# A change to a kernel

A Trainium2 kernel in raw Bass. Each change is traced through the code before it is run; then its result is given, and at the end why.

## The inputs

From the reference program:

~~~python
kernel_name = 'mk_decoder_postln_d1_seqx_r4_9a6dfa'
~~~

The reference program's inputs, by name, type and shape:

~~~text
x: float32 [16, 256, 512]
ctx_2048: float32 [16, 256, 512]
L0_attn_Wq: float32 [512, 512]
L0_attn_bq: float32 [512]
L0_attn_Bq: float32 [16, 512]
L0_attn_Aq: float32 [512, 16]
L0_attn_Wk: float32 [512, 512]
L0_attn_bk: float32 [512]
L0_attn_Bk: float32 [16, 512]
L0_attn_Ak: float32 [512, 16]
L0_attn_Wv: float32 [512, 512]
L0_attn_bv: float32 [512]
L0_attn_Bv: float32 [16, 512]
L0_attn_Av: float32 [512, 16]
L0_attn_Wo: float32 [512, 512]
L0_attn_bo: float32 [512]
L0_attn_Bo: float32 [16, 512]
L0_attn_Ao: float32 [512, 16]
L0_xattn_decay: float32 [1, 16, 1]
L0_ffn_w1: float32 [2048, 512]
L0_ffn_b1: float32 [2048]
L0_ffn_ln_g: float32 [2048]
L0_ffn_ln_b: float32 [2048]
L0_ffn_w2: float32 [512, 2048]
L0_ffn_b2: float32 [512]
~~~

## The kernel

This version passes the check below. Parts that the changes do not touch are left out, as marked.

~~~python
from contextlib import ExitStack
import numpy as np
import concourse.bass as bass
from concourse import mybir
F32 = mybir.dt.float32
F32R = mybir.dt.float32r
BF16 = mybir.dt.bfloat16
FP8 = mybir.dt.float8e4
ACT = mybir.ActivationFunctionType
ALU = mybir.AluOpType
AX_X = mybir.AxisListType.X
P = 128
NB = 16
T = 256
NT = T // P
D = 512
KC = D // P
HEADS = 16
HD = D // HEADS
GH = P // HD
NG = HEADS // GH
RANK = 16
LORA_SCALE = 8.0 / RANK
SM_SCALE = float(HD) ** -0.5
INNER = 2048
FC = INNER // P
FW = 512
NF = INNER // FW
EPS = 1e-5
QMAX = 127.0
SCAN_SCALE = 2.0 ** -48
SCAN_EPS = EPS * SCAN_SCALE * SCAN_SCALE
STATE_MAX = 1e16
VAR_LIMIT = float(np.finfo(np.float32).max) / D * SCAN_SCALE * SCAN_SCALE
ROUND = 12582912.0
NPART = 3
NROW = NPART * NPART
SHIFT_ROW = 3 * HD
STACK = SHIFT_ROW + 2
AHEAD = 3
def count(b, per_batch, k):
    return (b + AHEAD) * per_batch + k
def h_bank(n):
    return (6, 7, 7, 6)[n]
def decoder_kernel(nc, x, xT, ctxT, W, Bm, At, bq, bk, bv, bo, decay, w1T, b1, ln_g, ln_b, w2T, b2, out):
    stack_scratch = nc.dram_tensor("stack_scratch", (6, HD, GH, T), F32, kind="Internal").ap()
    b1_scratch = nc.dram_tensor("b1_scratch", (NPART, INNER), BF16, kind="Internal").ap()
    with ExitStack() as ctx:
        def sb(name, shape, dt):
            return ctx.enter_context(nc.sbuf_tensor(name, shape, dt))
# ... lines 51 to 55 left out
        b_tile = sb("b_tile", [P, INNER], F32)
# ... lines 57 to 83 left out
        rows = [sb(f"rows{i}", [P, NT, D], F32) for i in range(2)]
# ... lines 85 to 101 left out
        bank = [ctx.enter_context(nc.psum_tensor(f"bank{i}", [P, FW], F32)) for i in range(8)]
        sems = {}
        def sem(name):
            sems[name] = ctx.enter_context(nc.semaphore(name))
            return sems[name]
# ... lines 107 to 125 left out
        PE, AC, DV, PO, SP = "pe", "act", "dve", "pool", "sp"
        table = [
            (PE, "shifted_ready", 16), (PE, "scores_ready", 16), (PE, "qk_ready", 4), (PE, "v_ready", 2),
            (PE, "shiftT_ready", 4), (PE, "pv_ready", 4), (PE, "o_ready", 2), (PE, "rT_ready", 2),
            (PE, "xT_ready", 2), (PE, "f_ready", 8), (PE, "hT_ready", 4), (PE, "y_ready", 2),
            (AC, "probs_ready", 16), (AC, "v_stored", 2), (AC, "qk_hi", 8), (AC, "shiftT_stored", 4),
            (AC, "ctx_squared", 1), (AC, "x_squared", 2), (AC, "xqT_stored", 4), (AC, "silu_done", 8),
            (AC, "gelu_done", 2), (AC, "h_var", 2), (AC, "h_normed", 2), (AC, "z_squared", 2), (AC, "hqT_stored", 4),
            (DV, "qk_lo", 8), (DV, "max_done", 16), (DV, "shift_split", 8), (DV, "attn_done", 8),
            (DV, "scan_done", 5), (DV, "ln1", 8), (DV, "ln2", 10), (DV, "x_quant", 16), (DV, "z_quant", 18),
            (DV, "ln3", 8),
            (PO, "x_split", 2), (PO, "attn_split", 8), (PO, "res1", 2), (PO, "res2", 2), (PO, "rstd1", 4),
            (PO, "rstd2", 4), (PO, "rstd3", 4), (PO, "x_rms", 2), (PO, "h_stat", 8), (PO, "g_mul", 2),
            (PO, "z_rms", 4),
            (SP, "xT_loaded", 16), (SP, "x_loaded", 16), (SP, "ctx_loaded", 16), (SP, "scratch_written", 6 * 64),
            (SP, "out_stored", 32),
# ... lines 142 to 145 left out
        S = {n: sem(n) for _, n, _ in table}
        def start(eng, who):
            for w, n, k in table:
                if w == who:
                    eng.sem_inc(S[n], AHEAD * k)
        def wait(eng, name, b, k):
            eng.wait_ge(S[name], count(b, per[name], k))
        def wait_apart(eng, name, b, k):
            wait(eng, name, b, k)
            eng.sem_inc(waits_passed, 1)
        def alive(j, lag):
            return True if not isinstance(j, int) else 0 <= j - lag < NB
        def group_after(j, c, n):
            return j + (c + n) // NG, (c + n) % NG
        def exists(b):
            return not isinstance(b, int) or 0 <= b < NB
        def batches(eng, body):
            body(0, 0)
            body(1, 1)
            with eng.Fori(1, NB // 2 - 1) as i:
                body(2 * i, 0)
                body(2 * i + 1, 1)
            for j in range(NB - 2, NB + 2):
                body(j, j % 2)
        X_MAX, X_AX, X_INV, X_SC, X_MUL, X_DEQ, X_IDEQ, X_R1, X_R2, X_SS, X_MS, X_RMS = range(12)
        Z_MAX, Z_AX, Z_INV, Z_SC, Z_MUL, Z_DEQ, Z_RMS = range(7)
        H_SUM, H_NMEAN, H_VS, H_VE, H_RSTD, H_NB, H_ZSS, H_ZMS = range(8)
        def lora(m):
            t = (*rows, v_sb, ctx_sb)[m][0:RANK, :, :].rearrange("p a b -> p (a b)")
            return t[:, 0:D], t[:, D:2 * D]
        staged = {"q": h[0][:, :], "k": h[1][:, :], "v": probs[:, :, :, :].rearrange("p a b c -> p (a b c)"),
                  "o": h[0][:, :]}
        def flat(t):
            return t.rearrange("p a b -> p (a b)")
# ... lines 180 to 211 left out
            def ffn_chunk(n):
                src = w1T[:, n, :] if n < 4 else flat(w2T[:, 4 * (n - 4):4 * (n - 3), :])
                sp.dma_start(h[n % 2][:, :], src).then_inc(u_ffw[n % 2], 16)
            def write_parts(b, c):
                wait_apart(sp, "qk_lo", b, 2 * (c + 1))
                if not (isinstance(b, int) and (b, c) == (0, 0)):
                    sp.wait_ge(stacked, 32 * (NG * b + c))
                for slot, part in enumerate((0, 1, 1, 2, 2, 3)):
                    sp.dma_start(stack_scratch[slot].rearrange("p j t -> j p t"),
                                 qk_parts[:, part, :].bitcast(F32)).then_inc(S["scratch_written"], 16)
# ... lines 222 to 224 left out
            def body(j, par):
                for c in range(NG):
                    if c == 0 and exists(j + 1) and alive(j, 0):
                        wait_apart(sp, "x_split", j, 2)
                        sp.dma_start(xT_in[:, :, :], xT[j + 1]).then_inc(S["xT_loaded"], 16)
                    if isinstance(j, int) and j < 2:
                        for n in (2 * c, 2 * c + 1):
                            if j == 0 and n == 0:
                                sp.wait_ge(u_bo, 1)
                            elif j == 0 and n == 1:
                                sp.wait_ge(u_lo, 2)
                            elif j == 0 or n < 2:
                                sp.wait_ge(u_abs, n - 1 if j == 0 else 7 + n)
                            else:
                                sp.wait_ge(u_tern, n - 1)
                            ffn_chunk(n)
                    b, g = group_after(j, c, 2)
                    if exists(b) and alive(j, 0):
                        write_parts(b, g)
                    if c == 2 and alive(j, 0):
                        wait_apart(sp, "rT_ready", j - 1, 2)
                        sp.dma_start(ctx_sb[:, :, :], ctxT[j]).then_inc(S["ctx_loaded"], 16)
                    if c == 0 and alive(j, 1):
                        wait_apart(sp, "out_stored", j - 3, 32)
                        sp.dma_start(rows[1 - par][:, :, :],
                                     x[j - 1].rearrange("(q p) d -> p q d", p=P)).then_inc(S["x_loaded"], 16)
                    if c == 3 and alive(j, 2):
                        for q in range(NT):
                            wait_apart(sp, "ln3", j - 2, 4 * (q + 1))
                            sp.dma_start(out[j - 2, q * P:(q + 1) * P, :],
                                         rows[par][:, q, :]).then_inc(S["out_stored"], 16)
# ... lines 256 to 258 left out
        def _(po):
# ... lines 260 to 274 left out
            def x_split(b):
                wait(po, "xT_loaded", b, 16)
                wait(po, "qk_ready", b - 1, 4)
                wait_apart(po, "v_ready", b - 1, 2)
                po.tensor_scalar(flat(xT_hi[:, :, :]), flat(xT_in[:, :, :]), 1.0, 0.0, ALU.mult,
                                 ALU.add).then_inc(S["x_split"], 1)
                wait(po, "x_split", b, 1)
                po.tensor_tensor(flat(xT_lo[:, :, :]), flat(xT_in[:, :, :]), flat(xT_hi[:, :, :].bitcast(F32)),
                                 ALU.subtract).then_inc(S["x_split"], 1)
            def attn_split(b, c):
                wait_apart(po, "attn_done", b, 2 * (c + 1))
                if c == 0:
                    wait_apart(po, "o_ready", b - 1, 2)
                po.tensor_scalar(attn_hi[:, c, :], attn[:, :], 1.0, 0.0, ALU.mult,
                                 ALU.add).then_inc(S["attn_split"], 1)
                wait(po, "attn_split", b, 2 * c + 1)
                po.tensor_tensor(attn_lo[:, c, :], attn[:, :], attn_hi[:, c, :].bitcast(F32),
                                 ALU.subtract).then_inc(S["attn_split"], 1)
            def inverse_std(name, ln, b, q, k):
                wait_apart(po, f"ln{ln}", b, k)
                r = rstd[:, ln - 1, q, :]
                po.tensor_scalar(r[:, 0:1], mean_var[:, ln - 1, q, 1:2], 1.0,
                                 SCAN_EPS if ln == 2 else EPS, ALU.mult, ALU.add).then_inc(S[name], 1)
                wait(po, name, b, 2 * q + 1)
                po.tensor_tensor(r[:, 1:2], r[:, 0:1], neg_half[:, :], ALU.pow).then_inc(S[name], 1)
            def res1(b, par):
                wait(po, "x_loaded", b, 16)
                for q in range(NT):
                    po.tensor_tensor(rows[par][:, q, :], rows[par][:, q, :], bo_tile[:, :],
                                     ALU.add).then_inc(S["res1"], 1)
            def res2(b, par):
                wait(po, "x_squared", b, 2)
                for q in range(NT):
                    wait(po, "x_quant", b, 13 + 2 * q)
                    po.tensor_tensor(rows[par][:, q, :], rows[par][:, q, :], b2_tile[:, :],
                                     ALU.add).then_inc(S["res2"], 1)
            def x_rms(b):
                wait(po, "x_squared", b, 2)
                wait_apart(po, "x_quant", b - 1, 5)
                po.tensor_scalar(qx[:, X_MS, :], qx[:, X_SS, :], 1.0 / D, EPS, ALU.mult,
                                 ALU.add).then_inc(S["x_rms"], 1)
                wait(po, "x_rms", b, 1)
                for q in range(NT):
                    last = po.tensor_tensor(qx[:, X_RMS, q:q + 1], qx[:, X_MS, q:q + 1], neg_half[:, :], ALU.pow)
                last.then_inc(S["x_rms"], 1)
            def neg_mean(b, q):
                wait_apart(po, "gelu_done", b, q + 1)
                po.tensor_scalar(fs[:, q, H_NMEAN:H_NMEAN + 1], fs[:, q, H_SUM:H_SUM + 1], -1.0 / INNER, 0.0,
                                 ALU.mult, ALU.add).then_inc(S["h_stat"], 1)
            def h_rstd(b, q):
                f = fs[:, q, :]
                wait_apart(po, "h_var", b, q + 1)
                po.tensor_scalar(f[:, H_VE:H_VE + 1], f[:, H_VS:H_VS + 1], 1.0 / INNER, EPS, ALU.mult,
                                 ALU.add).then_inc(S["h_stat"], 1)
                wait(po, "h_stat", b, 3 + 3 * q)
                po.tensor_tensor(f[:, H_RSTD:H_RSTD + 1], f[:, H_VE:H_VE + 1], neg_half[:, :],
                                 ALU.pow).then_inc(S["h_stat"], 1)
                wait(po, "h_stat", b, 4 + 3 * q)
                po.tensor_tensor(f[:, H_NB:H_NB + 1], f[:, H_NMEAN:H_NMEAN + 1], f[:, H_RSTD:H_RSTD + 1],
                                 ALU.mult).then_inc(S["h_stat"], 1)
            def g_mul(b, q):
                wait(po, "h_normed", b, q + 1)
                po.tensor_tensor(h[q][:, :], h[q][:, :], g_tile[:, :], ALU.mult).then_inc(S["g_mul"], 1)
            def z_rms(b, q):
                f = fs[:, q, :]
                wait(po, "z_squared", b, q + 1)
                wait_apart(po, "z_quant", b - 1, 9 * q + 6)
                po.tensor_scalar(f[:, H_ZMS:H_ZMS + 1], f[:, H_ZSS:H_ZSS + 1], 1.0 / INNER, EPS, ALU.mult,
                                 ALU.add).then_inc(S["z_rms"], 1)
                wait(po, "z_rms", b, 2 * q + 1)
                po.tensor_tensor(fz[:, q, Z_RMS:Z_RMS + 1], f[:, H_ZMS:H_ZMS + 1], neg_half[:, :],
                                 ALU.pow).then_inc(S["z_rms"], 1)
            def stack(b, c):
                wait(po, "scratch_written", b, 96 * (c + 1))
                wait_apart(po, "shifted_ready", b, 4 * (c - 1))
                for a, dst in enumerate((q_stack, k_stack)):
                    po.dma_start(dst[c % 2][0:SHIFT_ROW, :, :],
                                 stack_scratch[3 * a:3 * a + 3].rearrange("s p j t -> (s p) j t")
                                 ).then_inc(stacked, 16)
            po.wait_ge(u_pool, 14)
            x_split(0)
            stack(0, 0)
            stack(0, 1)
            po.wait_ge(u_bo, 1)
            po.wait_ge(u_const, 16 * 12)
            def body(j, par):
                if alive(j, 2):
                    neg_mean(j - 2, 0)
                    neg_mean(j - 2, 1)
                    h_rstd(j - 2, 0)
                    h_rstd(j - 2, 1)
                if alive(j, 0):
                    stack(j, 2)
                if alive(j, 1):
                    res1(j - 1, 1 - par)
                if alive(j, 2):
                    g_mul(j - 2, 0)
                if alive(j, 0):
                    attn_split(j, 0)
                if alive(j, 1):
                    inverse_std("rstd1", 1, j - 1, 0, 3)
                    inverse_std("rstd1", 1, j - 1, 1, 6)
                if alive(j, 2):
                    g_mul(j - 2, 1)
                if alive(j, 0) and exists(j + 1):
                    x_split(j + 1)
                if alive(j, 1):
                    inverse_std("rstd2", 2, j - 1, 0, 3)
                    inverse_std("rstd2", 2, j - 1, 1, 6)
                if alive(j, 0):
                    stack(j, 3)
                if alive(j, 2):
                    z_rms(j - 2, 0)
                if alive(j, 0):
                    attn_split(j, 1)
                if alive(j, 1):
                    x_rms(j - 1)
                if alive(j, 1):
                    res2(j - 1, 1 - par)
                if alive(j, 0):
                    if exists(j + 1):
                        stack(j + 1, 0)
                    attn_split(j, 2)
                if alive(j, 2):
                    z_rms(j - 2, 1)
                    inverse_std("rstd3", 3, j - 2, 0, 3)
                if alive(j, 0):
                    if exists(j + 1):
                        stack(j + 1, 1)
                    attn_split(j, 3)
                if alive(j, 2):
                    inverse_std("rstd3", 3, j - 2, 1, 7)
            batches(po, body)
        @block.scalar
        def _(ac):
            start(ac, AC)
            for m, n in enumerate("qkvo"):
# ... lines 412 to 414 left out
            def probs_of(b, c, kt):
                for u in (2 * kt, 2 * kt + 1):
                    kt, pair = divmod(u, 2)
                    wait(ac, "shifted_ready", b, 4 * c + u + 1)
                    if u == 0:
                        wait(ac, "pv_ready", b, c)
                    ac.activation(probs[:, kt, 2 * pair:2 * pair + 2, :].rearrange("p a b -> p (a b)"),
                                  bank[2 + u % 2][:, :], ACT.Exp, scale=SM_SCALE).then_inc(S["probs_ready"], 1)
            def qk_hi(b, c):
                wait(ac, "qk_ready", b, c + 1)
                wait(ac, "scratch_written", b, 96 * c)
                for i in range(2):
                    ac.activation(qk_parts[:, 1 + i, :], bank[5][:, i * T:(i + 1) * T], ACT.Identity,
                                  bias=bias_qk[:, i, c:c + 1]).then_inc(S["qk_hi"], 1)
            def shiftT(b, c):
                wait(ac, "shiftT_ready", b, c + 1)
                for i in range(2):
                    last = ac.activation(q_stack[c % 2][SHIFT_ROW:STACK, 2 * i:2 * i + 2, :].rearrange("p a b -> p (a b)"),
                                         bank[i][0:2, :], ACT.Identity)
                last.then_inc(S["shiftT_stored"], 1)
            def v_store(b):
                wait(ac, "pv_ready", b - 1, 4)
                for q in range(NT):
                    wait(ac, "v_ready", b, q + 1)
                    ac.activation(v_sb[:, q, :], bank[6 + q][:, :], ACT.Identity).then_inc(S["v_stored"], 1)
            def ctx_square(b):
                wait(ac, "ctx_loaded", b, 16)
                ac.activation(flat(ctx_sb[:, :, :]), flat(ctx_sb[:, :, :]), ACT.Square,
                              scale=SCAN_SCALE ** 0.5).then_inc(S["ctx_squared"], 1)
            def x_square(b, par):
                for q in range(NT):
                    wait(ac, "ln2", b, 8 + 2 * q)
                    wait(ac, "x_rms", b - 1, 1)
                    wait(ac, "x_squared", b, q)
                    ac.activation(junk_x[:, :], rows[par][:, q, :], ACT.Square,
                                  accum_out=qx[:, X_SS, q:q + 1]).then_inc(S["x_squared"], 1)
            def xqT_store(b):
                for q in range(NT):
                    wait(ac, "xT_ready", b, q + 1)
                    wait(ac, "f_ready", b - 1, 8)
                    t = bank[6 + q][:, :].bitcast(BF16)
                    ac.activation(xqT[:, q, :, :].rearrange("p a b -> p (a b)"), t[:, 0:D],
                                  ACT.Identity).then_inc(S["xqT_stored"], 1)
                    ac.activation(invT[:, q, :], t[0:NROW, D:D + P], ACT.Identity).then_inc(S["xqT_stored"], 1)
            def silu(b, q):
                for n in range(NF):
                    u = NF * q + n
                    wait(ac, "f_ready", b, u + 1)
                    if n == 0:
                        wait(ac, "z_quant", b - 1, 9 * (q + 1))
                    ac.activation(h[q][:, n * FW:(n + 1) * FW], bank[6 + u % 2][:, :], ACT.Silu,
                                  scale=qx[:, X_DEQ, q:q + 1]).then_inc(S["silu_done"], 1)
            def gelu(b, q):
                wait(ac, "silu_done", b, NF * (q + 1))
                wait(ac, "h_stat", b - 1, q + 1)
                ac.activation(h[q][:, :], h[q][:, :], ACT.Gelu,
                              accum_out=fs[:, q, H_SUM:H_SUM + 1]).then_inc(S["gelu_done"], 1)
            def h_var(b, q):
                wait(ac, "h_stat", b, q + 1)
                if q == 0:
                    wait(ac, "z_squared", b - 1, 2)
                else:
                    wait(ac, "h_var", b, 1)
                ac.activation(junk[:, :], h[q][:, :], ACT.Square, bias=fs[:, q, H_NMEAN:H_NMEAN + 1],
                              accum_out=fs[:, q, H_VS:H_VS + 1]).then_inc(S["h_var"], 1)
            def h_norm(b, q):
                wait(ac, "h_stat", b, 5 + 3 * q)
                ac.activation(h[q][:, :], h[q][:, :], ACT.Identity, scale=fs[:, q, H_RSTD:H_RSTD + 1],
                              bias=fs[:, q, H_NB:H_NB + 1]).then_inc(S["h_normed"], 1)
            def z_square(b, q):
                wait(ac, "z_quant", b, 9 * q + 1)
                if q == 0:
                    wait(ac, "h_var", b, 2)
                else:
                    wait(ac, "z_squared", b, 1)
                ac.activation(junk[:, :], h[q][:, :], ACT.Square,
                              accum_out=fs[:, q, H_ZSS:H_ZSS + 1]).then_inc(S["z_squared"], 1)
            def hqT_store(b, q):
                wait(ac, "y_ready", b, q)
                for half in range(2):
                    n = 2 * q + half
                    wait(ac, "hT_ready", b, n + 1)
                    ac.activation(hqT[:, half * 8:half * 8 + 8, :].rearrange("p a b -> p (a b)"),
                                  bank[h_bank(n)][:, :].bitcast(BF16), ACT.Identity).then_inc(S["hqT_stored"], 1)
            def weight_sums(n):
                ac.wait_ge(u_ffw[n % 2], 16 * (n // 2 + 1))
                if n:
                    ac.wait_ge(u_abs, n)
                ac.activation(junk[:, :], h[n % 2][:, :], ACT.Abs, accum_out=w_abs[:, n:n + 1]).then_inc(u_abs, 1)
            qk_hi(0, 0)
            qk_hi(0, 1)
            def body(j, par):
                for c in range(NG):
                    if alive(j, 0):
                        shiftT(j, c)
                    if c == 3 and alive(j, 2):
                        z_square(j - 2, 1)
                    if c == 3 and alive(j, 0):
                        ctx_square(j)
                    b, g = group_after(j, c, 2)
                    if alive(j, 0) and exists(b):
                        qk_hi(b, g)
                    if alive(j, 0):
                        probs_of(j, c, 0)
                    if c == 0 and alive(j, 2):
                        h_var(j - 2, 0)
                        h_var(j - 2, 1)
                    if c == 1 and alive(j, 2):
                        z_square(j - 2, 0)
                    if c == 2 and alive(j, 1):
                        xqT_store(j - 1)
                    if c == 3 and alive(j, 2):
                        hqT_store(j - 2, 1)
                    if alive(j, 0):
                        probs_of(j, c, 1)
                    if c == 0 and alive(j, 0):
                        v_store(j)
                    if isinstance(j, int) and j == 0:
                        weight_sums(2 * c)
                        weight_sums(2 * c + 1)
                    if c == 0 and alive(j, 2):
                        h_norm(j - 2, 0)
                        h_norm(j - 2, 1)
                    if c == 1 and alive(j, 1):
                        x_square(j - 1, 1 - par)
                    if c == 2 and alive(j, 2):
                        hqT_store(j - 2, 0)
                    if c == 3 and alive(j, 1):
                        if isinstance(j, int) and j == 1:
                            ac.wait_ge(u_tern, 8)
                        silu(j - 1, 0)
                        silu(j - 1, 1)
                        gelu(j - 1, 0)
                        gelu(j - 1, 1)
            batches(ac, body)
        @block.vector
        def _(dv):
            start(dv, DV)
            for m, n in enumerate("qkvo"):
                dv.wait_ge(u_w[n], 16)
                dv.wait_ge(u_merge, m + 1)
                for kc in range(KC):
                    w = staged[n][:, kc * D:(kc + 1) * D]
                    dv.scalar_tensor_tensor(w, bank[4 * (m % 2) + kc][:, :], LORA_SCALE, w, ALU.mult,
                                            ALU.add).then_inc(u_merged, 1)
                dv.wait_ge(u_hi, m + 1)
                dv.tensor_tensor(flat(w_lo[n][:, :, :]), staged[n], flat(w_hi[n][:, :, :].bitcast(F32)),
                                 ALU.subtract).then_inc(u_lo, 1)
            dv.wait_ge(u_const, 16 * 12)
            dv.wait_ge(u_fold, 1)
            dv.tensor_tensor(bo_tile[:, :], bank[0][:, :], bo_tile[:, :], ALU.add).then_inc(u_bo, 1)
            b1_col, b1_r1, b1_r2 = (x_round[:, k * FC:(k + 1) * FC] for k in range(3))
            b1_p = [x_q[:, 0, k * FC:(k + 1) * FC] for k in range(3)]
# ... lines 568 to 576 left out
            def maxima(b, c, qt):
                for u in (2 * qt, 2 * qt + 1):
                    pair = u % 2
                    wait(dv, "scores_ready", b, 4 * c + u + 1)
                    dv.tensor_reduce(neg_max[:, qt, 2 * pair:2 * pair + 2],
                                     bank[u % 2][:, :].rearrange("p (a b) -> p a b", a=2), axis=AX_X, op=ALU.max,
                                     negate=True).then_inc(S["max_done"], 1)
            def shift_split(b, c):
                wait(dv, "max_done", b, 4 * (c + 1))
                wait(dv, "shiftT_ready", b, c)
                dv.tensor_copy(shift[:, :, 0, :], neg_max[:, :, :]).then_inc(S["shift_split"], 1)
                wait(dv, "shift_split", b, 2 * c + 1)
                dv.tensor_tensor(shift[:, :, 1, :], neg_max[:, :, :], shift[:, :, 0, :].bitcast(F32),
                                 ALU.subtract).then_inc(S["shift_split"], 1)
            def qk_lo(b, c):
                wait(dv, "qk_hi", b, 2 * (c + 1))
                for i in range(2):
                    dv.scalar_tensor_tensor(qk_parts[:, 3 * i, :], bank[5][:, i * T:(i + 1) * T],
                                            bias_qk[:, i, c:c + 1], qk_parts[:, 1 + i, :].bitcast(F32), ALU.add,
                                            ALU.subtract).then_inc(S["qk_lo"], 1)
            def attn_norm(b, c):
                wait(dv, "pv_ready", b, c + 1)
                wait(dv, "attn_done", b, 2 * c)
                wait(dv, "attn_split", b, 2 * c)
                dv.reciprocal(attn[:, :], bank[4][:, T:2 * T]).then_inc(S["attn_done"], 1)
                wait(dv, "attn_done", b, 2 * c + 1)
                dv.tensor_tensor(attn[:, :], bank[4][:, 0:T], attn[:, :], ALU.mult).then_inc(S["attn_done"], 1)
            def scan(b):
                wait(dv, "ctx_squared", b, 1)
                for c in range(KC):
                    dv.tensor_tensor_scan(ctx_sb[:, c, :], decay_col[:, c:c + 1].to_broadcast([P, T]),
                                          ctx_sb[:, c, :], 0.0, ALU.mult, ALU.add).then_inc(S["scan_done"], 1)
                wait(dv, "scan_done", b, KC)
                dv.tensor_scalar(flat(ctx_sb[:, :, :]), flat(ctx_sb[:, :, :]), STATE_MAX, -STATE_MAX, ALU.min,
                                 ALU.max).then_inc(S["scan_done"], 1)
            def statistics(ln, b, q, k, tile_rows):
                name = f"ln{ln}"
                wait(dv, name, b, k)
                dv.bn_stats(stats[:, ln - 1, q, :], tile_rows).then_inc(S[name], 1)
                wait_apart(dv, name, b, k + 1)
                dv.bn_aggr(mean_var[:, ln - 1, q, :], stats[:, ln - 1, q, :]).then_inc(S[name], 1)
            def normalise(ln, b, q, x_rows):
                r = rstd[:, ln - 1, q, 1:2]
                wait(dv, f"rstd{ln}", b, 2 * (q + 1))
                if ln == 2:
                    dv.scalar_tensor_tensor(r, mean_var[:, ln - 1, q, 1:2], VAR_LIMIT, r, ALU.is_le,
                                            ALU.mult).then_inc(S["ln2"], 1)
                    wait(dv, "ln2", b, 7 + 2 * q)
                dv.tensor_scalar(x_rows[:, q, :], x_rows[:, q, :], mean_var[:, ln - 1, q, 0:1], r, ALU.subtract,
                                 ALU.mult).then_inc(S[f"ln{ln}"], 1)
            def layernorm1(b, par):
                for q in range(NT):
                    wait(dv, "o_ready", b, q + 1)
                    wait(dv, "res1", b, q + 1)
                    dv.tensor_tensor(rows[par][:, q, :], bank[6 + q][:, :], rows[par][:, q, :],
                                     ALU.add).then_inc(S["ln1"], 1)
                    statistics(1, b, q, 3 * q + 1, rows[par][:, q, :])
                for q in range(NT):
                    normalise(1, b, q, rows[par])
            def layernorm2(b, par):
                for q in range(NT):
                    wait(dv, "rT_ready", b, q + 1)
                    wait(dv, "ln1", b, 7 + q)
                    dv.scalar_tensor_tensor(rows[par][:, q, :], bank[6 + q][:, :], SCAN_SCALE, rows[par][:, q, :],
                                            ALU.add, ALU.mult).then_inc(S["ln2"], 1)
                    statistics(2, b, q, 3 * q + 1, rows[par][:, q, :])
                for q in range(NT):
                    normalise(2, b, q, rows[par])
            def quantise_x(b, par):
                def f(k):
                    return qx[:, k, :]
                step = [0]
                def done(ins):
                    step[0] += 1
                    ins.then_inc(S["x_quant"], 1)
                    wait(dv, "x_quant", b, step[0])
                wait(dv, "ln2", b, 10)
                wait(dv, "silu_done", b - 1, 8)
                wait(dv, "xT_ready", b - 1, 2)
                done(dv.tensor_reduce(f(X_MAX), rows[par][:, :, :], axis=AX_X, op=ALU.max,
                                      apply_absolute_value=True))
                wait(dv, "x_rms", b, 2)
                done(dv.tensor_tensor(f(X_AX), f(X_MAX), f(X_RMS), ALU.mult))
                done(dv.tensor_scalar(f(X_INV), f(X_AX), 1e-5, 1.0 / QMAX, ALU.max, ALU.mult))
                done(dv.reciprocal(f(X_SC), f(X_INV)))
                done(dv.tensor_tensor(f(X_MUL), f(X_SC), f(X_RMS), ALU.mult))
                done(dv.tensor_scalar(f(X_DEQ), f(X_INV), w_mean[:, 0:1], None, ALU.mult))
                done(dv.reciprocal(f(X_IDEQ), f(X_DEQ)))
                left = f(X_IDEQ)
                for k in range(NPART):
                    part = inv_parts[:, :, NPART * k:NPART * (k + 1)]
                    done(dv.tensor_copy(part, left.unsqueeze(2).to_broadcast([P, NT, NPART])))
                    if k < NPART - 1:
                        rest = f((X_R1, X_R2)[k])
                        done(dv.tensor_tensor(rest, left, inv_parts[:, :, NPART * k], ALU.subtract))
                        left = rest
                for q in range(NT):
                    done(dv.tensor_scalar(x_round[:, :], rows[par][:, q, :], qx[:, X_MUL, q:q + 1], ROUND,
                                          ALU.mult, ALU.add))
                    done(dv.tensor_scalar(x_q[:, q, :], x_round[:, :], ROUND + QMAX, ROUND, ALU.min, ALU.subtract))
            def z_add(b, q):
                wait(dv, "g_mul", b, q + 1)
                dv.tensor_tensor(h[q][:, :], h[q][:, :], b_tile[:, :], ALU.add).then_inc(S["z_quant"], 1)
                wait(dv, "z_quant", b, 9 * q + 1)
                dv.tensor_reduce(fz[:, q, Z_MAX:Z_MAX + 1], h[q][:, :], axis=AX_X, op=ALU.max,
                                 apply_absolute_value=True).then_inc(S["z_quant"], 1)
            def quantise_z(b, q):
                def f(k):
                    return fz[:, q, k:k + 1]
                step = [9 * q + 2]
                def done(ins):
                    step[0] += 1
                    ins.then_inc(S["z_quant"], 1)
                    wait(dv, "z_quant", b, step[0])
                wait(dv, "z_quant", b, 9 * q + 2)
                wait(dv, "z_rms", b, 2 * (q + 1))
                done(dv.tensor_tensor(f(Z_AX), f(Z_MAX), f(Z_RMS), ALU.mult))
                done(dv.tensor_scalar(f(Z_INV), f(Z_AX), 1e-5, 1.0 / QMAX, ALU.max, ALU.mult))
                done(dv.reciprocal(f(Z_SC), f(Z_INV)))
                done(dv.tensor_tensor(f(Z_MUL), f(Z_SC), f(Z_RMS), ALU.mult))
                wait(dv, "ln3", b - 1, 4 * q + 1)
                done(dv.tensor_scalar(f(Z_DEQ), f(Z_INV), w_mean[:, 1:2], None, ALU.mult))
                wait(dv, "z_squared", b, q + 1)
                done(dv.tensor_scalar(h[q][:, :], h[q][:, :], f(Z_MUL), ROUND, ALU.mult, ALU.add))
                wait(dv, "hT_ready", b, 2 * q)
                done(dv.tensor_scalar(hq[:, :], h[q][:, :], ROUND + QMAX, ROUND, ALU.min, ALU.subtract))
            def layernorm3(b, q, par):
                wait(dv, "y_ready", b, q + 1)
                wait(dv, "res2", b, q + 1)
                dv.scalar_tensor_tensor(rows[par][:, q, :], bank[6 + q][:, :], fz[:, q, Z_DEQ:Z_DEQ + 1],
                                        rows[par][:, q, :], ALU.mult, ALU.add).then_inc(S["ln3"], 1)
                statistics(3, b, q, 4 * q + 1, rows[par][:, q, :])
                normalise(3, b, q, rows[par])
            def ternary(n):
                dst = w1[:, n, :] if n < 4 else flat(w2[:, 4 * (n - 4):4 * (n - 3), :])
                w = h[n % 2][:, :]
                dv.wait_ge(u_ffw[n % 2], 16 * (4 + n // 2 + 1))
                dv.tensor_scalar(w, w, w_scale[:, n // 4:n // 4 + 1], ROUND, ALU.mult, ALU.add).then_inc(u_mul, 1)
                dv.wait_ge(u_mul, 2 * n + 1)
                dv.tensor_scalar(w, w, ROUND + 1.0, ROUND - 1.0, ALU.min, ALU.max).then_inc(u_mul, 1)
                dv.wait_ge(u_mul, 2 * n + 2)
                dv.tensor_scalar(dst, w, ROUND, None, ALU.subtract, saturate=False).then_inc(u_tern, 1)
            def weight_scales():
                dv.wait_ge(u_abs, 8)
                dv.tensor_reduce(w_sum[:, :], w_abs[:, :].rearrange("p (a b) -> p a b", a=2), axis=AX_X,
                                 op=ALU.add).then_inc(u_scale, 1)
                dv.wait_ge(u_tot, 1)
                dv.tensor_scalar(w_mean[:, :], bank[6][:, 0:2], 1.0 / (D * INNER), 1e-5, ALU.mult,
# ... lines 725 to 734 left out
            def body(j, par):
                if isinstance(j, int) and j == 1:
                    weight_scales()
                for c in range(NG):
                    if c == 0 and alive(j, 1):
                        scan(j - 1)
                    if c == 1 and alive(j, 2):
                        z_add(j - 2, 0)
                    if c == 2 and alive(j, 1):
                        quantise_x(j - 1, 1 - par)
                    if c == 3 and alive(j, 2):
                        quantise_z(j - 2, 1)
                    b, g = group_after(j, c, 2)
                    if alive(j, 0) and exists(b):
                        qk_lo(b, g)
                    b, g = group_after(j, c, 1)
                    if alive(j, 0) and exists(b):
                        maxima(b, g, 0)
                    if c == 1 and alive(j, 1):
                        layernorm2(j - 1, 1 - par)
                    if c == 2 and alive(j, 2):
                        quantise_z(j - 2, 0)
                    if c == 3 and alive(j, 2):
                        layernorm3(j - 2, 0, par)
                    if alive(j, 0) and exists(b):
                        maxima(b, g, 1)
                        shift_split(b, g)
                    if isinstance(j, int) and j == 1:
                        ternary(2 * c)
                        ternary(2 * c + 1)
                    if c == 2 and alive(j, 2):
                        z_add(j - 2, 1)
                    if alive(j, 0):
                        attn_norm(j, c)
                    if c == 0 and alive(j, 1):
                        layernorm1(j - 1, 1 - par)
                    if c == 3 and alive(j, 2):
                        layernorm3(j - 2, 1, par)
            batches(dv, body)
        @block.tensor
        def _(pe):
            start(pe, PE)
            pe.wait_ge(u_lora, 16 * 8)
            for m in range(4):
# ... lines 779 to 794 left out
            def split_product(psum, terms):
                pairs = [p for lh, ll, rh, rl in terms for p in ((lh, rh), (lh, rl), (ll, rh))]
                for i, (lhsT, rhs) in enumerate(pairs):
                    last = pe.matmul(psum, lhsT, rhs, start=(i == 0), stop=(i == len(pairs) - 1))
                return last
            def qk(b, c):
                wait(pe, "x_split", b, 2)
                wait(pe, "qk_lo", b, 2 * c)
                for i, n in enumerate("qk"):
                    last = split_product(
                        bank[5][:, i * T:(i + 1) * T],
                        [(w_hi[n][:, kc, c * P:(c + 1) * P], w_lo[n][:, kc, c * P:(c + 1) * P],
                          xT_hi[:, kc, :], xT_lo[:, kc, :]) for kc in range(KC)])
                last.then_inc(S["qk_ready"], 1)
# ... lines 809 to 821 left out
            def shiftT(b, c):
                wait(pe, "shift_split", b, 2 * (c + 1))
                for i in range(GH):
                    for qt in range(NT):
                        at = (i % 2) * T + qt * P
                        last = pe.transpose(bank[i // 2][0:2, at:at + P],
                                            shift[:, qt, :, i].bitcast(F32), ident[:, :])
                last.then_inc(S["shiftT_ready"], 1)
# ... lines 830 to 864 left out
            def take(j, name, index):
                at = [u[:2] for u in users].index((name, index))
                mine = users[at]
                for back in range(1, len(users) + 1):
                    n = (at - back) % len(users)
                    _, _, lag, where, reader, k = users[n]
                    it = j - (1 if n >= at else 0)
                    if where == mine[3] and alive(it, lag):
                        wait(pe, reader, it - lag, k)
                        break
                return bank[mine[3]]
            def v(j, q):
                p = take(j, "v", q)
                wait(pe, "x_split", j, 2)
                split_product(p[:, :], [(xT_hi[:, kc, q * P:(q + 1) * P], xT_lo[:, kc, q * P:(q + 1) * P],
                                         w_hi["v"][:, kc, :], w_lo["v"][:, kc, :])
                                        for kc in range(KC)]).then_inc(S["v_ready"], 1)
            def o(j, q):
                p = take(j, "o", q)
                wait(pe, "attn_split", j - 1, 8)
                split_product(p[:, :], [(attn_hi[:, kc, q * P:(q + 1) * P], attn_lo[:, kc, q * P:(q + 1) * P],
                                         w_hi["o"][:, kc, :], w_lo["o"][:, kc, :])
                                        for kc in range(KC)]).then_inc(S["o_ready"], 1)
            def r(j, q):
                p = take(j, "r", q)
                wait(pe, "scan_done", j - 1, 5)
                for kc in range(KC):
                    last = pe.transpose(p[:, kc * P:(kc + 1) * P], ctx_sb[:, kc, q * P:(q + 1) * P], ident[:, :])
                last.then_inc(S["rT_ready"], 1)
            def xq(j, q):
                p = take(j, "x", q)[:, :].bitcast(BF16)
                wait(pe, "x_quant", j - 1, 14 + 2 * q)
                for kc in range(KC):
                    pe.transpose(p[:, kc * P:(kc + 1) * P], x_q[:, q, kc * P:(kc + 1) * P], ident_bf[:, :])
                pe.transpose(p[0:NROW, D:D + P], inv_parts[:, q, 0:NROW], ident_bf[:, :]).then_inc(S["xT_ready"], 1)
            def f(j, u):
                q, n = divmod(u, NF)
                p = take(j, "f", u)
                wait_apart(pe, "xqT_stored", j - 1, 2 * (q + 1))
                for kc in range(KC):
                    pe.matmul(p[:, :], xqT[:, q, kc, :], w1[:, kc, n * FW:(n + 1) * FW], start=(kc == 0), stop=False)
                pe.matmul(p[:, :], invT[:, q, :], b1_rows[:, n * FW:(n + 1) * FW], start=False,
                          stop=True).then_inc(S["f_ready"], 1)
            def hT(j, n):
                p = take(j, "h", n)[:, :].bitcast(BF16)
                wait(pe, "z_quant", j - 2, 9 * (n // 2 + 1))
                for i in range(8):
                    k = 8 * (n % 2) + i
                    last = pe.transpose(p[:, i * P:(i + 1) * P], hq[:, k * P:(k + 1) * P], ident_bf[:, :])
                last.then_inc(S["hT_ready"], 1)
            def y(j, q):
                p = bank[6] if q == 0 else take(j, "y", q)
                wait_apart(pe, "hqT_stored", j - 2, 2 * (q + 1))
                for k in range(FC):
                    last = pe.matmul(p[:, :], hqT[:, k, :], w2[:, k, :], start=(k == 0), stop=(k == FC - 1))
                last.then_inc(S["y_ready"], 1)
# ... lines 921 to 925 left out
            def body(j, par):
                if isinstance(j, int) and j == 1:
                    pe.wait_ge(u_scale, 1)
                    pe.matmul(bank[6][:, 0:2], ones[:, 0:1].to_broadcast([P, P]), w_sum[:, :], start=True,
                              stop=True).then_inc(u_tot, 1)
                    pe.wait_ge(u_scale, 2)
                for c in range(NG):
                    b, g = group_after(j, c, 2)
                    if alive(j, 0) and exists(b):
                        qk(b, g)
                    if alive(j, 0):
                        shifted(j, c, 0)
                    b, g = group_after(j, c, 1)
                    follows = alive(j, 0) and exists(b)
                    if follows:
                        scores(b, g, 0)
                    if c == 0 and alive(j, 0):
                        v(j, 0)
                        v(j, 1)
                    if c == 1 and alive(j, 1):
                        r(j, 0)
                        r(j, 1)
                    if c == 2 and alive(j, 1):
                        xq(j, 0)
                        xq(j, 1)
                    if c == 3 and alive(j, 2):
                        hT(j, 2)
                        hT(j, 3)
                    if alive(j, 0):
                        shifted(j, c, 1)
                    if follows:
                        scores(b, g, 1)
                    if c == 0 and alive(j, 1):
                        o(j, 0)
                    if c == 2 and alive(j, 2):
                        hT(j, 0)
                        hT(j, 1)
                    if c == 3 and alive(j, 1):
                        if isinstance(j, int) and j == 1:
                            pe.wait_ge(u_tern, 8)
                            pe.wait_ge(u_b1_in, 16 * NPART)
                        for u in range(NT * NF):
                            f(j, u)
                    if alive(j, 0):
                        weighted(j, c)
                    if c == 0 and alive(j, 1):
                        o(j, 1)
                    if c in (2, 3) and alive(j, 2):
                        y(j, c - 2)
                    if follows:
                        shiftT(b, g)
            batches(pe, body)
def kernel(**inputs):
# ... lines 979 to 982 left out
    def put(name, value):
        arrays[name] = np.ascontiguousarray(value)
    def channels_first(v):
        return v.reshape(NB, T, KC, P).transpose(0, 3, 2, 1)
# ... lines 987 to 1004 left out
    ap = {n: nc.dram_tensor(n, v.shape, mybir.dt.from_np(v.dtype), kind="ExternalInput").ap()
          for n, v in arrays.items()}
    out = nc.dram_tensor("out", (NB, T, D), F32, kind="ExternalOutput").ap()
# ... lines 1008 to 1014 left out
~~~

## The check

Each version is built for the chip and then run in the instruction-level simulator with its race detector on. The run must end, and the outputs must be finite and agree with the reference within bounds. A version can fail by a data race, a semaphore race, a deadlock, NaN or inf, wrong values, a read of memory that it has not written, or a refusal by the build. The simulator fills memory that was never written with NaN and refuses most reads of bytes that still belong to an earlier tile. The race detector takes semaphore waits and drains, with what follows from them, as order. Queue order serves between TensorE's matmuls and transposes, except in the row-tile case below; on another engine it does not order a compute instruction's write after an earlier compute instruction's read, whatever the distance. It also counts as data races, when nothing orders them, two engines on one PSUM bank and 32-partition quadrant, reads included; two matmuls from different row tiles of one tiling mode into one bank and quadrant; and two Pool instructions in which different Q7 cores both read or both write the same 16 partitions, the cores being counted from each operand's start partition. A wait on an engine's compute instruction covers its earlier compute instructions. Most reads of SBUF or PSUM bytes last written under another tensor's name are refused, padding included.

## Change 1, to the kernel above

~~~diff
--- before.py
+++ after.py
@@ -132,7 +132,7 @@
             (AC, "ctx_squared", 1), (AC, "x_squared", 2), (AC, "xqT_stored", 4), (AC, "silu_done", 8),
             (AC, "gelu_done", 2), (AC, "h_var", 2), (AC, "h_normed", 2), (AC, "z_squared", 2), (AC, "hqT_stored", 4),
             (DV, "qk_lo", 8), (DV, "max_done", 16), (DV, "shift_split", 8), (DV, "attn_done", 8),
-            (DV, "scan_done", 5), (DV, "ln1", 8), (DV, "ln2", 10), (DV, "x_quant", 16), (DV, "z_quant", 18),
+            (DV, "scan_done", 5), (DV, "ln1", 8), (DV, "ln2", 10), (DV, "x_quant", 16), (DV, "z_added", 4), (DV, "z_quant", 14),
             (DV, "ln3", 8),
             (PO, "x_split", 2), (PO, "attn_split", 8), (PO, "res1", 2), (PO, "res2", 2), (PO, "rstd1", 4),
             (PO, "rstd2", 4), (PO, "rstd3", 4), (PO, "x_rms", 2), (PO, "h_stat", 8), (PO, "g_mul", 2),
@@ -338,7 +338,7 @@
             def z_rms(b, q):
                 f = fs[:, q, :]
                 wait(po, "z_squared", b, q + 1)
-                wait_apart(po, "z_quant", b - 1, 9 * q + 6)
+                wait_apart(po, "z_quant", b - 1, 7 * q + 4)
                 po.tensor_scalar(f[:, H_ZMS:H_ZMS + 1], f[:, H_ZSS:H_ZSS + 1], 1.0 / INNER, EPS, ALU.mult,
                                  ALU.add).then_inc(S["z_rms"], 1)
                 wait(po, "z_rms", b, 2 * q + 1)
@@ -359,16 +359,13 @@
             po.wait_ge(u_const, 16 * 12)
             def body(j, par):
                 if alive(j, 2):
-                    neg_mean(j - 2, 0)
-                    neg_mean(j - 2, 1)
                     h_rstd(j - 2, 0)
+                    g_mul(j - 2, 0)
                     h_rstd(j - 2, 1)
                 if alive(j, 0):
                     stack(j, 2)
                 if alive(j, 1):
                     res1(j - 1, 1 - par)
-                if alive(j, 2):
-                    g_mul(j - 2, 0)
                 if alive(j, 0):
                     attn_split(j, 0)
                 if alive(j, 1):
@@ -385,23 +382,28 @@
                     stack(j, 3)
                 if alive(j, 2):
                     z_rms(j - 2, 0)
+                if alive(j, 1):
+                    x_rms(j - 1)
                 if alive(j, 0):
                     attn_split(j, 1)
                 if alive(j, 1):
-                    x_rms(j - 1)
-                if alive(j, 1):
                     res2(j - 1, 1 - par)
+                if alive(j, 2):
+                    z_rms(j - 2, 1)
                 if alive(j, 0):
                     if exists(j + 1):
                         stack(j + 1, 0)
                     attn_split(j, 2)
                 if alive(j, 2):
-                    z_rms(j - 2, 1)
                     inverse_std("rstd3", 3, j - 2, 0, 3)
+                if alive(j, 0) and exists(j + 1):
+                    stack(j + 1, 1)
+                if alive(j, 1):
+                    neg_mean(j - 1, 0)
                 if alive(j, 0):
-                    if exists(j + 1):
-                        stack(j + 1, 1)
                     attn_split(j, 3)
+                if alive(j, 1):
+                    neg_mean(j - 1, 1)
                 if alive(j, 2):
                     inverse_std("rstd3", 3, j - 2, 1, 7)
             batches(po, body)
@@ -461,7 +463,7 @@
                     u = NF * q + n
                     wait(ac, "f_ready", b, u + 1)
                     if n == 0:
-                        wait(ac, "z_quant", b - 1, 9 * (q + 1))
+                        wait(ac, "z_quant", b - 1, 7 * (q + 1))
                     ac.activation(h[q][:, n * FW:(n + 1) * FW], bank[6 + u % 2][:, :], ACT.Silu,
                                   scale=qx[:, X_DEQ, q:q + 1]).then_inc(S["silu_done"], 1)
             def gelu(b, q):
@@ -482,7 +484,7 @@
                 ac.activation(h[q][:, :], h[q][:, :], ACT.Identity, scale=fs[:, q, H_RSTD:H_RSTD + 1],
                               bias=fs[:, q, H_NB:H_NB + 1]).then_inc(S["h_normed"], 1)
             def z_square(b, q):
-                wait(ac, "z_quant", b, 9 * q + 1)
+                wait(ac, "z_added", b, 2 * q + 1)
                 if q == 0:
                     wait(ac, "h_var", b, 2)
                 else:
@@ -507,8 +509,6 @@
                 for c in range(NG):
                     if alive(j, 0):
                         shiftT(j, c)
-                    if c == 3 and alive(j, 2):
-                        z_square(j - 2, 1)
                     if c == 3 and alive(j, 0):
                         ctx_square(j)
                     b, g = group_after(j, c, 2)
@@ -517,7 +517,7 @@
                     if alive(j, 0):
                         probs_of(j, c, 0)
                     if c == 0 and alive(j, 2):
-                        h_var(j - 2, 0)
+                        h_norm(j - 2, 0)
                         h_var(j - 2, 1)
                     if c == 1 and alive(j, 2):
                         z_square(j - 2, 0)
@@ -533,10 +533,11 @@
                         weight_sums(2 * c)
                         weight_sums(2 * c + 1)
                     if c == 0 and alive(j, 2):
-                        h_norm(j - 2, 0)
                         h_norm(j - 2, 1)
                     if c == 1 and alive(j, 1):
                         x_square(j - 1, 1 - par)
+                    if c == 1 and alive(j, 2):
+                        z_square(j - 2, 1)
                     if c == 2 and alive(j, 2):
                         hqT_store(j - 2, 0)
                     if c == 3 and alive(j, 1):
@@ -546,6 +547,7 @@
                         silu(j - 1, 1)
                         gelu(j - 1, 0)
                         gelu(j - 1, 1)
+                        h_var(j - 1, 0)
             batches(ac, body)
         @block.vector
         def _(dv):
@@ -676,19 +678,19 @@
                     done(dv.tensor_scalar(x_q[:, q, :], x_round[:, :], ROUND + QMAX, ROUND, ALU.min, ALU.subtract))
             def z_add(b, q):
                 wait(dv, "g_mul", b, q + 1)
-                dv.tensor_tensor(h[q][:, :], h[q][:, :], b_tile[:, :], ALU.add).then_inc(S["z_quant"], 1)
-                wait(dv, "z_quant", b, 9 * q + 1)
+                dv.tensor_tensor(h[q][:, :], h[q][:, :], b_tile[:, :], ALU.add).then_inc(S["z_added"], 1)
+                wait(dv, "z_added", b, 2 * q + 1)
                 dv.tensor_reduce(fz[:, q, Z_MAX:Z_MAX + 1], h[q][:, :], axis=AX_X, op=ALU.max,
-                                 apply_absolute_value=True).then_inc(S["z_quant"], 1)
+                                 apply_absolute_value=True).then_inc(S["z_added"], 1)
             def quantise_z(b, q):
                 def f(k):
                     return fz[:, q, k:k + 1]
-                step = [9 * q + 2]
+                step = [7 * q]
                 def done(ins):
                     step[0] += 1
                     ins.then_inc(S["z_quant"], 1)
                     wait(dv, "z_quant", b, step[0])
-                wait(dv, "z_quant", b, 9 * q + 2)
+                wait(dv, "z_added", b, 2 * (q + 1))
                 wait(dv, "z_rms", b, 2 * (q + 1))
                 done(dv.tensor_tensor(f(Z_AX), f(Z_MAX), f(Z_RMS), ALU.mult))
                 done(dv.tensor_scalar(f(Z_INV), f(Z_AX), 1e-5, 1.0 / QMAX, ALU.max, ALU.mult))
@@ -700,13 +702,12 @@
                 done(dv.tensor_scalar(h[q][:, :], h[q][:, :], f(Z_MUL), ROUND, ALU.mult, ALU.add))
                 wait(dv, "hT_ready", b, 2 * q)
                 done(dv.tensor_scalar(hq[:, :], h[q][:, :], ROUND + QMAX, ROUND, ALU.min, ALU.subtract))
-            def layernorm3(b, q, par):
+            def layernorm3_sum(b, q, par):
                 wait(dv, "y_ready", b, q + 1)
                 wait(dv, "res2", b, q + 1)
                 dv.scalar_tensor_tensor(rows[par][:, q, :], bank[6 + q][:, :], fz[:, q, Z_DEQ:Z_DEQ + 1],
                                         rows[par][:, q, :], ALU.mult, ALU.add).then_inc(S["ln3"], 1)
                 statistics(3, b, q, 4 * q + 1, rows[par][:, q, :])
-                normalise(3, b, q, rows[par])
             def ternary(n):
                 dst = w1[:, n, :] if n < 4 else flat(w2[:, 4 * (n - 4):4 * (n - 3), :])
                 w = h[n % 2][:, :]
@@ -738,12 +739,12 @@
                 for c in range(NG):
                     if c == 0 and alive(j, 1):
                         scan(j - 1)
-                    if c == 1 and alive(j, 2):
-                        z_add(j - 2, 0)
                     if c == 2 and alive(j, 1):
                         quantise_x(j - 1, 1 - par)
                     if c == 3 and alive(j, 2):
+                        layernorm3_sum(j - 2, 0, par)
                         quantise_z(j - 2, 1)
+                        normalise(3, j - 2, 0, rows[par])
                     b, g = group_after(j, c, 2)
                     if alive(j, 0) and exists(b):
                         qk_lo(b, g)
@@ -754,22 +755,23 @@
                         layernorm2(j - 1, 1 - par)
                     if c == 2 and alive(j, 2):
                         quantise_z(j - 2, 0)
-                    if c == 3 and alive(j, 2):
-                        layernorm3(j - 2, 0, par)
                     if alive(j, 0) and exists(b):
                         maxima(b, g, 1)
                         shift_split(b, g)
                     if isinstance(j, int) and j == 1:
                         ternary(2 * c)
                         ternary(2 * c + 1)
-                    if c == 2 and alive(j, 2):
+                    if c == 0 and alive(j, 2):
+                        z_add(j - 2, 0)
+                    if c == 1 and alive(j, 2):
                         z_add(j - 2, 1)
                     if alive(j, 0):
                         attn_norm(j, c)
                     if c == 0 and alive(j, 1):
                         layernorm1(j - 1, 1 - par)
                     if c == 3 and alive(j, 2):
-                        layernorm3(j - 2, 1, par)
+                        layernorm3_sum(j - 2, 1, par)
+                        normalise(3, j - 2, 1, rows[par])
             batches(dv, body)
         @block.tensor
         def _(pe):
@@ -907,7 +909,7 @@
                           stop=True).then_inc(S["f_ready"], 1)
             def hT(j, n):
                 p = take(j, "h", n)[:, :].bitcast(BF16)
-                wait(pe, "z_quant", j - 2, 9 * (n // 2 + 1))
+                wait(pe, "z_quant", j - 2, 7 * (n // 2 + 1))
                 for i in range(8):
                     k = 8 * (n % 2) + i
                     last = pe.transpose(p[:, i * P:(i + 1) * P], hq[:, k * P:(k + 1) * P], ident_bf[:, :])
~~~

### Trace

1. The diff, hunk by hunk.
 - Table: `z_quant` 18 becomes `z_added` 4 plus `z_quant` 14.
 - `z_rms`: wait on `z_quant` of b-1 at 7q+4.
 - Pool body: `neg_mean` moves to the end of the previous trip, as `neg_mean(j - 1, …)`. `g_mul(0)` goes between the two `h_rstd`. `x_rms` goes before `attn_split(j, 1)`, `z_rms(1)` before `stack(j+1, 0)`, and `stack(j+1, 1)` before `neg_mean`.
 - Act: `silu` wait 7(q+1); `z_square` waits on `z_added`; `h_var(0)` at the end of the previous trip; `h_norm(0)` before `h_var(1)`; `z_square(1)` in c=1.
 - DVE: `z_add` uses `z_added`; `quantise_z` counts from 7q; `layernorm3` is split; `z_add` 0/1 go to c=0/1.
 - PE: `hT` waits 7(n//2+1).
 Touched data include `h`, `fs`, `fz`, `junk`, `rows`, bank 6 and bank 7. No shape changes and no buffer is added, only one semaphore.

2. Counts for `z_added` and `z_quant`. `z_add(b,0)` gives 1 and 2, `z_add(b,1)` gives 3 and 4. `quantise_z` has seven `done` calls: AX, INV, SC, MUL, DEQ, h, hq, so q=0 ends at 7 and q=1 at 14. For b=0 the first `z_added` wait is 3·4+1=13, against 12 from `start`, which walks the same table. The last batch, b=15, ends at 18·4+4=76, as increments demand. `per` comes from lines left out; the table entry is printed. In `z_rms`, 7q+4 is the MUL step, the last reader of `Z_RMS`; the old 9q+6 was the same step. `silu` at 7(q+1) and `hT` at 7 or 14 name the hq write. The numbers agree.

3. Counts for `h_stat`. Pool order per batch is neg_mean 0 (1), neg_mean 1 (2), h_rstd 0 (3,4,5), h_rstd 1 (6,7,8). At trip 1 `neg_mean(0,·)` runs, at trip 2 `h_rstd(0,·)`, then `neg_mean(1,·)`. Trip 16 does `neg_mean(15,·)`, trip 17 `h_rstd(15,·)`, with `alive(17, 1)` false. Hence 3+3q, 4+3q and 5+3q still name the right steps, on one incrementing engine.

4. Counts for `ln3`. The order is sum 0, stats, aggr (3), normalise 0 (4), then 5, 6, 7, 8. `quantise_z(1)` between them increments only `z_quant`. The SP wait at 4(q+1) still means normalise q.

5. Are `h` accesses ordered? Chain for q=0: gelu → `neg_mean(b,0)` waits `gelu_done` → `h_var` waits `h_stat` 1 → `h_rstd` waits `h_var` 1 → `h_norm` waits `h_stat` 5 → `g_mul` waits `h_normed` → `z_add` waits `g_mul`. `h_norm(0)` therefore overwrites `h[0]` only after `h_var(0)` has read it. `z_square` waits `z_added` 2q+1. The quantising write of `h[q]` waits `z_squared` and, through `wait(dv, "z_added", b, 2 * (q + 1))`, its own reduce. The next silu waits the last `z_quant` step. Closed for both q.

6. Does early `h_var(b,0)` overwrite something live in `fs` or `junk`? It runs at the end of trip b+1. `H_VS` of b-1 was read by `h_rstd(b-1,0)` at the start of that trip, and `neg_mean(b,0)`, whose increment is awaited, follows it on Pool; a wait on a compute instruction covers its engine's earlier compute instructions. `junk`: `wait(ac, "z_squared", b - 1, 2)` is met in c=1 of the same trip. For b=0, the `weight_sums` writes are covered by u_abs 8 → scales → `u_tern` 8, awaited before silu. `h_var(1)` waits `h_var` 1, `z_square(0)` waits `h_var` 2, `z_square(1)` waits `z_squared` 1.

7. `neg_mean(b,q)` writes `H_NMEAN`, formerly read by Act and by Pool's own `H_NB` product. Queue order does not serve for Pool's write after read. `gelu_done(b)` comes after Act's `h_norm(b-1,q)`, which awaited `h_stat` 5 or 8, so the product's completion is known to Pool. `gelu` overwrites `H_SUM` after `h_stat(b-1, q+1)`. `H_RSTD` and `H_NB` are rewritten only after `h_var(b,q+1)`, later on Act than `h_norm(b-1)`. Closed.

8. `H_ZSS` by `z_square(b)` against `z_rms(b-1)`: `z_added(b)` follows `g_mul(b)`, which follows last trip's `z_rms` on Pool. `Z_MAX`: the earlier AX step was awaited inside `done`. `Z_DEQ`: `ln3(b-1, 4q+1)` stays.

9. Banks. `layernorm3_sum(0)` reads bank 6 after `y_ready` 1. `hT(j,3)` next takes bank 6 (`h_bank(3)` is 6); the `users` table is left out, so its reader entry is not visible, but the read only moves earlier and no writer moves. Sum 1 stays on bank 7, after `y(j,1)`.

10. Deadlock at a middle trip j, start. Pool `h_rstd(j-2,0)` needs `h_var` 1 from trip j-1. Act c=0 needs shifted, then `h_norm(0)` on `h_stat` 5. Pool `g_mul(0)`, then `h_rstd(1)` on `h_var` 2, which Act issues after `h_norm(0)`. Does delaying `stack(j,2)` block this? `shifted(j,0)` uses stack 0, `scores(j,1)` stack 1; `qk_hi(j,2)` waits `write_parts(j,1)`, needing `stack(j,0)`. No. DVE c=0 waits `g_mul` 1 before `attn_norm(j,0)`, and Pool passes `g_mul(0)` before `attn_split(j,0)`. No cycle.

11. Middle. DVE c=1 `z_add(1)` needs `g_mul(1)`, which on Pool follows rstd1 of j-1, fed by DVE c=0, and `h_norm(1)`, Act c=0. Pool `x_rms` needs `x_square`, fed by `layernorm2` before `z_add(1)`. `attn_split(j,1)` is first needed by `attn_norm(j,2)`. DVE `quantise_x` needs `x_rms`, now earlier. `res2` then `z_rms(1)`: x_quant 15 comes from DVE c=2's first item; `z_squared` 2 from Act c=1. No cycle.

12. End. DVE c=3 starts with sum 0 on `y_ready` 1, issued by PE at the end of c=2, and res2 of the previous trip. `quantise_z(1)` needs `z_rms(1)`, earlier on Pool. Normalise 0 needs rstd3, which on Pool follows `stack(j+1,0)` (qk_lo of c=2) and `attn_split(j,2)` (DVE c=2). `stack(j+1,1)` needs `qk_lo(j+1,1)`, after that normalise, and shifted 16, after `hT(j,2..3)`, fed by `quantise_z(1)`. `neg_mean(j-1,0)` follows that stack and waits gelu; gelu needs silu, f, hqT store and no later Pool item. Act's `h_var(j-1,0)` waits only `neg_mean(0)`. `attn_split(j,3)` needs PE `weighted(j,3)` after f, whose bank pacing is silu. `neg_mean(1)` needs gelu 1, issued before `h_var`. No cycle.

13. Edges. Trip 1: `neg_mean(0,0)` follows silu's `u_tern` 8, which DVE gives at c=3 without needing it. Trip 16: no stacks remain; `neg_mean(15)` and `h_var(15,0)` pair. Trip 17: `h_norm(15,0)` onward is complete. The lines left out (users, scores, shifted, weighted) are not among the diff's lines.

14. Weighing. No fault found. The riskiest new access is `h_var(j - 1, 0)` at the end of the previous trip, writing `H_VS` and `junk`; `wait(ac, "h_stat", b, q + 1)` and `wait(ac, "z_squared", b - 1, 2)` close it. The riskiest wait is DVE c=3 normalise 0 before `qk_lo`, closed by Pool's rstd3 standing before `stack(j + 1, 1)`. The forecast is that the version passes.

Verdict before the run: it passes the check (chance of passing: 92 in 100).

### Result

The version passed the check.

## Why change 1 passed

A near version deadlocked:

~~~text
DeadlockException: Deadlock detected!
simulate(): machine quiescent with 6 timeline(s) still parked — deadlock:
  Core 0: DVE waits for an instruction of its own.
  The program has branches, so an instruction said to be still to come may never run.
  Core 0: DVE is stuck at I-3321 (TensorReduce, kernel.py:683): z_quant (Sem158) is 57 and must be >= 64. DVE I-3185 (TensorTensor, kernel.py:681) adds 1 on each pass of its loop, and DVE is stuck in that loop at I-3321; 107 more instructions would add to it.
[cut]
~~~

From that version to this one (the hunks that bear on the fault; 3 others are left out):

~~~diff
--- before.py
+++ after.py
@@ -133,5 +133,5 @@
             (AC, "gelu_done", 2), (AC, "h_var", 2), (AC, "h_normed", 2), (AC, "z_squared", 2), (AC, "hqT_stored", 4),
             (DV, "qk_lo", 8), (DV, "max_done", 16), (DV, "shift_split", 8), (DV, "attn_done", 8),
-            (DV, "scan_done", 5), (DV, "ln1", 8), (DV, "ln2", 10), (DV, "x_quant", 16), (DV, "z_quant", 18),
+            (DV, "scan_done", 5), (DV, "ln1", 8), (DV, "ln2", 10), (DV, "x_quant", 16), (DV, "z_added", 4), (DV, "z_quant", 14),
             (DV, "ln3", 8),
             (PO, "x_split", 2), (PO, "attn_split", 8), (PO, "res1", 2), (PO, "res2", 2), (PO, "rstd1", 4),
@@ -485,5 +485,5 @@
                               bias=fs[:, q, H_NB:H_NB + 1]).then_inc(S["h_normed"], 1)
             def z_square(b, q):
-                wait(ac, "z_quant", b, 9 * q + 1)
+                wait(ac, "z_added", b, 2 * q + 1)
                 if q == 0:
                     wait(ac, "h_var", b, 2)
@@ -679,17 +679,17 @@
             def z_add(b, q):
                 wait(dv, "g_mul", b, q + 1)
-                dv.tensor_tensor(h[q][:, :], h[q][:, :], b_tile[:, :], ALU.add).then_inc(S["z_quant"], 1)
-                wait(dv, "z_quant", b, 9 * q + 1)
+                dv.tensor_tensor(h[q][:, :], h[q][:, :], b_tile[:, :], ALU.add).then_inc(S["z_added"], 1)
+                wait(dv, "z_added", b, 2 * q + 1)
                 dv.tensor_reduce(fz[:, q, Z_MAX:Z_MAX + 1], h[q][:, :], axis=AX_X, op=ALU.max,
-                                 apply_absolute_value=True).then_inc(S["z_quant"], 1)
+                                 apply_absolute_value=True).then_inc(S["z_added"], 1)
             def quantise_z(b, q):
                 def f(k):
                     return fz[:, q, k:k + 1]
-                step = [9 * q + 2]
+                step = [7 * q]
                 def done(ins):
                     step[0] += 1
                     ins.then_inc(S["z_quant"], 1)
                     wait(dv, "z_quant", b, step[0])
-                wait(dv, "z_quant", b, 9 * q + 2)
+                wait(dv, "z_added", b, 2 * (q + 1))
                 wait(dv, "z_rms", b, 2 * (q + 1))
                 done(dv.tensor_tensor(f(Z_AX), f(Z_MAX), f(Z_RMS), ALU.mult))
~~~

The reorder puts `z_add(j - 2, 1)` in c=1, ahead of `quantise_z(j - 2, 0)` in c=2. DVE order per batch is therefore add 0, reduce 0, add 1, reduce 1, then seven quantising steps for q=0. An absolute count on one semaphore holds only if the increments that it counts arrive before any that it leaves out. That rule follows from the code and the message.

The near version kept both kinds of step on `z_quant`, 18 per batch. For batch 0 `start` gives 3·18=54. Add 0, reduce 0 and add 1 bring it to 57. The reduce of `z_add(0, 1)` then waits for `9 * q + 1`, that is 54+10=64. The missing seven are the `done` steps of `quantise_z(0, 0)`, which stand later on the same DVE queue. The message says exactly this: DVE waits for itself, 57 against 64.

Here `wait(dv, "z_added", b, 2 * q + 1)` asks for 12+3=15 for that reduce, and add 1 is the third `z_added` increment, so 15 is reached. `step = [7 * q]` keeps `z_quant` purely in `quantise_z` order. The kernel before the change had the shared count safely because `quantise_z(j - 2, 0)` stood before `z_add(j - 2, 1)` within c=2.

The trace in hindsight. The forecast was right. Step 2 decided it: it recounted 1 to 4 on `z_added` and 7, 14 on `z_quant`, but did not say that the new DVE order would break a shared count, and step 14 named other places as riskiest. Step 12 is false in "waits only `neg_mean(0)`": `h_var(j - 1, 0)` also waits `z_squared` of batch j-2 at 2, met by `z_square(j - 2, 1)` in c=1 of the same trip. Step 2 leans on the unprinted `per`, step 9 on `users`, step 10 on `scores` and `shifted`, step 12 on `weighted` and `shifted`. The pass settles these doubts for the simulator only; a chip run is not run.

To carry over. When a reorder moves a later sub-step ahead of another on an engine that counts both on one semaphore, list the increments in their new issue order and compare every absolute wait. Separate semaphores keep each count in its own order.
